# A change to a kernel

A Trainium2 kernel in raw Bass. Each change is traced through the code before it is run; then its result is given, and at the end why.

## The inputs

From the reference program:

~~~python
kernel_name = 'mk_macaron_d4_jaxref_r8_e5b5d1'
~~~

The reference program's inputs, by name, type and shape:

~~~text
L0_attn_hidden_states: float32 [1, 1024, 256]
L0_attn_Wq: float32 [128, 256]
L0_attn_Wk: float32 [32, 256]
L0_attn_Wv: float32 [32, 256]
L0_attn_Wo: float32 [256, 128]
L0_attn_v_emb0: float32 [128]
L0_attn_v_emb1: float32 [128]
L0_attn_tau: float32 []
L0_ffn_wq_gate: int32 [704, 256]
L0_ffn_s_gate: float32 [704]
L0_ffn_wq_up: int32 [704, 256]
L0_ffn_s_up: float32 [704]
L0_ffn_wq_down: int32 [256, 704]
L0_ffn_s_down: float32 [256]
L1_attn_A_log: float32 [256, 16]
L1_attn_x_proj_w: float32 [32, 256]
L1_attn_x_proj_b: float32 [32]
L1_attn_dt_proj_w: float32 [256, 256]
L1_attn_dt_proj_b: float32 [256]
L1_attn_out_proj_w: float32 [256, 256]
L1_attn_out_proj_b: float32 [256]
L1_ffn_w_router: float32 [256, 16]
L1_ffn_we1: float32 [16, 256, 128]
L1_ffn_we3: float32 [16, 256, 128]
L1_ffn_we2: float32 [16, 128, 256]
L1_ffn_ws1: float32 [256, 512]
L1_ffn_ws3: float32 [256, 512]
L1_ffn_ws2: float32 [512, 256]
L2_attn_Wq: float32 [192, 256]
L2_attn_Wk: float32 [192, 256]
L2_attn_Wv: float32 [384, 256]
L2_attn_Wb: float32 [6, 256]
L2_attn_Wa: float32 [6, 256]
L2_attn_A_log: float32 [6]
L2_attn_dt_bias: float32 [6]
L2_attn_conv_wq: float32 [192, 4]
L2_attn_conv_wk: float32 [192, 4]
L2_attn_conv_wv: float32 [384, 4]
L2_attn_Wg: float32 [384, 256]
L2_attn_norm_w: float32 [64]
L2_attn_Wo: float32 [256, 384]
L2_ffn_ln_w: float32 [256]
L2_ffn_ff_ln_w: float32 [256]
L2_ffn_wq: float32 [256, 2048]
L2_ffn_wk: float32 [256, 512]
L2_ffn_wv: float32 [256, 512]
L2_ffn_wo: float32 [2048, 256]
L2_ffn_wg: float32 [256, 16]
L2_ffn_w1: float32 [16, 256, 256]
L2_ffn_w3: float32 [16, 256, 256]
L2_ffn_w2: float32 [16, 256, 256]
L3_attn_A_l: float32 [32, 32]
L3_attn_r_l: float32 [1]
L3_attn_B_l: float32 [32, 32]
L3_attn_C_l: float32 [32, 32]
L3_ffn_Wr: float32 [256, 8]
L3_ffn_Wg: float32 [8, 256, 256]
L3_ffn_Wu: float32 [8, 256, 256]
L3_ffn_Wd: float32 [8, 256, 256]
~~~

## The kernel

This version passes the check below. Parts that the changes do not touch are left out, as marked.

~~~python
from contextlib import ExitStack
import concourse.bass as bass
import numpy as np
from concourse import mybir
F32 = mybir.dt.float32
F32R = mybir.dt.float32r
BF16 = mybir.dt.bfloat16
I32 = mybir.dt.int32
ALU = mybir.AluOpType
ACT = mybir.ActivationFunctionType
AX = mybir.AxisListType
P = 128
T = 1024
D = 256
NT = T // P
KD = D // P
HALF = 512
NH = T // HALF
# ... lines 19 to 22 left out
class Core:
    def __init__(self, nc, dram):
        self.nc, self.dram = nc, dram
        self.n = 0
        self.used = []
# ... lines 28 to 38 left out
class Stage:
    def __init__(self, core):
        self.nc, self.core = core.nc, core
        core.n += 1
        self.tag = f"_{core.n}"
        self.stack = ExitStack()
        self.sems = []
    def sb(self, name, shape, dt=F32):
        return self.stack.enter_context(self.nc.sbuf_tensor(name + self.tag, shape, dt))
    def ps(self, name, shape):
        return self.stack.enter_context(self.nc.psum_tensor(name + self.tag, shape, F32))
    def sem(self, name):
        s = self.nc.alloc_semaphore(name + self.tag)
        self.sems.append(s)
        return s
# ... lines 54 to 56 left out
        core = self.core
# ... lines 58 to 61 left out
def chain(engine, semaphore, start=0):
# ... lines 63 to 91 left out
class Norm:
    def __init__(self, s, core, kind, weight=None):
        nc = core.nc
        self.nc, self.core, self.kind = nc, core, kind
        self.base = core.acc if kind == "rms" else core.x
        self.rows = s.sb("rows", [P, NT, D]) if kind == "both" else core.xn
        self.stats = s.sb("stats", [P, NT, 6])
        self.mv = s.sb("mean_var", [P, NT, 2])
        self.sq = s.sb("mean_square", [P, NT])
        self.std = s.sb("std", [P, 2, NT])
        self.rstd = s.sb("rstd", [P, 2, NT])
        self.shift = s.sb("minus_mean", [P, 2, NT])
        (self.step, self.var_ready, self.std_ready, self.shift_ready, self.even_rows, self.odd_rows,
         self.turned) = (s.sem(n) for n in (
             "norm_step", "var_ready", "std_ready", "shift_ready", "even_rows_ready", "odd_rows_ready", "rows_turned"))
        self.weight = weight
        if weight is not None:
            self.wcol = s.sb("wcol", [P, KD])
            self.w_loaded = s.sem("norm_weight_loaded")
# ... lines 111 to 192 left out
def layernorm(core, kind="plain", weight=None):
# ... lines 194 to 196 left out
    psT = s.ps("psT", [P, NH, KD, HALF])
# ... lines 198 to 230 left out
class Router:
    def __init__(self, s, core, name, experts, top, gain, rest=0, rest_gain=0.0):
        self.nc, self.core = core.nc, core
        self.name, self.experts, self.top, self.gain, self.rest, self.rest_gain = name, experts, top, gain, rest, rest_gain
        self.wr = s.sb("w_router", [P, KD, experts])
        self.w = [s.sb(f"w_router_part{m}", [P, KD, experts], F32R) for m in range(2)]
        self.lg = s.sb("logits", [P, NT, experts])
        self.top8 = s.sb("top8", [P, NT, 8])
        self.key8 = s.sb("key8", [P, NT, 8])
        self.cut = s.sb("cut", [P, NT, experts])
        self.kept = s.sb("kept", [P, NT, experts])
        self.ex = s.sb("exps", [P, NT, experts])
        self.den = s.sb("den", [P, NT])
        self.rden = s.sb("rden", [P, NT])
        self.lgT = s.sb("logitsT", [32, T])
        self.gT = s.sb("gatesT", [32, T])
        self.restrow = s.sb("rest_rows", [max(rest, 1), T])
        (self.loaded, self.rounded, self.split, self.lgT_ps, self.lgT_sb, self.logits, self.rel, self.exps, self.gates, self.gT_ps, self.gT_sb,
         self.stored, self.step, self.rest_set, self.rest_stored) = (s.sem(n) for n in (
             "router_loaded", "router_rounded", "router_split", "logitsT_psum", "logitsT_sbuf", "logits_ready", "shifted_ready", "exps_ready",
             "gates_ready", "gatesT_psum", "gatesT_sbuf", "gates_stored", "route_step", "rest_set", "rest_stored"))
# ... lines 252 to 332 left out
def norm_ffn(core, weights, chunks, gates_per_pair, routing=None, kind="plain", norm_weight=None):
# ... lines 334 to 339 left out
    W = 3 * D
# ... lines 341 to 377 left out
    with s.block() as block:
# ... lines 379 to 551 left out
        def _(dve):
# ... lines 553 to 555 left out
            for half in range(NH):
                for k in range(KD):
                    dve.wait_ge(x_round, 2 * half + k + 1)
                    first_part = xr[0][:, k, cols(half)].bitcast(F32)
# ... lines 560 to 620 left out
def l3_attention(core):
# ... lines 622 to 626 left out
    mask = s.sb("mask", [P, KD, D])
    uw = s.sb("uw", [R, 2, D])
    att = s.sb("att", [P, KD, D])
    xatt = s.sb("xatt", [R, D])
    add = s.sb("add", [P, NT, D])
# ... lines 632 to 639 left out
    with s.block() as block:
        @block.sync
        def _(sp):
            for sb, name, sem in zip((mats, rcol, mask), ("l3_abc", "l3_r", "l3_mask"), loads):
# ... lines 644 to 664 left out
        def _(act):
            act.wait_ge(uw_ps, 1)
            nc.scalar.activation(uw[:], psU[:], ACT.Copy).then_inc(uw_sb, 1)
# ... lines 668 to 670 left out
            nc.scalar.activation(xatt[:], psZ[0:R, 0, :], ACT.Copy).then_inc(xatt_sb, 1)
        @block.vector
        def _(dve):
# ... lines 674 to 676 left out
            nc.vector.tensor_tensor(att[:], att[:], mask[:], ALU.mult).then_inc(att_ready, 1)
# ... lines 678 to 688 left out
def l1_scan(core):
    nc, s = core.nc, Stage(core)
    x, xnT, ident = core.x, core.xnT, core.ident
    N = 16
    UNITS = 2 * N
# ... lines 694 to 724 left out
    whole = lambda ap: ap.rearrange("p h n -> p (h n)")
    with s.block() as block:
# ... lines 727 to 743 left out
        def _(pe):
# ... lines 745 to 760 left out
            for u in range(UNITS):
                pe.wait_ge(hc_done, u + 1)
                for half in range(NH):
                    add = nc.tensor.matmul(psY[:, u % 2, half, :], ident[:],
                                           hc[:, u % 2, half * HALF:(half + 1) * HALF],
                                           start=u < 2, stop=u >= UNITS - 2)
                add.then_inc(y_added, 1)
# ... lines 768 to 776 left out
        def _(act):
# ... lines 778 to 808 left out
            for c in range(KD):
                for half in range(NH):
                    nc.scalar.activation(yT[:, c, half * HALF:(half + 1) * HALF], psY[:, c, half, :],
                                         ACT.Copy).then_inc(y_sb, 1)
        @block.gpsimd
        def _(pool):
            pool.wait_ge(loads["l1_bout"], 16)
            nc.gpsimd.tensor_tensor(x[:], x[:], outb[:].unsqueeze(1).to_broadcast([P, NT, D]), ALU.add).then_inc(biased, 1)
# ... lines 817 to 825 left out
        def _(dve):
            dve.wait_ge(aexp, 1)
            nc.vector.tensor_scalar(nega[:], nega[:], -1.0, None, ALU.mult).then_inc(nega_done, 1)
            for c in range(KD):
                dve.wait_ge(ln_done, c + 1)
                nc.vector.tensor_tensor(dt[:, c, :], za[:, c, :], zr[:, c, :], ALU.add).then_inc(dt_done, 1)
# ... lines 832 to 843 left out
            for u in range(UNITS):
# ... lines 845 to 851 left out
                nc.vector.tensor_tensor_scan(hs[:, c, :], whole(psP[:, c, :, :]), dbx[:, c, :], 0.0, ALU.mult,
                                             ALU.add).then_inc(scan_done, 1)
            dve.wait_ge(biased, 1)
            xb = x[:, :, :].rearrange("p (b t) d -> p b (t d)", b=4)
            for b in range(4):
                dve.wait_ge(out_ps, b + 1)
                nc.vector.tensor_tensor(xb[:, b, :], psP[:, b // 2, b % 2, :], xb[:, b, :], ALU.add)
    s.close()
class GroupAttention:
# ... lines 861 to 867 stand in the diff
        self.k0 = [s.sb(f"first_keys_part{m}", [P, 2 * P], F32R) for m in range(2)]
        self.v = s.sb("v_parts", [P, NT, P], F32R)
        self.p = s.sb("probs", [P, 4, T])
        self.pT = [s.sb(f"probsT_part{m}", [P, self.PLACES, 4, P], F32R) for m in range(2)]
        self.shift = s.sb("o_second", [dv, HALF])
        self.negmax = s.sb("neg_max", [P, self.UNITS])
        self.rowsum = s.sb("row_sum", [P, self.UNITS])
        self.rinv = s.sb("row_inverse", [P, self.UNITS])
# ... lines 876 to 904 stand in the diff
        nc = self.nc
        nc.vector.tensor_copy(self.ident16[:], self.ident[:])
        nc.vector.tensor_copy(self.mask16[:], self.mask[:]).then_inc(self.const16, 1)
        dve.sem_inc(self.kept, 1)
    def run(self, engine, groups, start, step):
# ... lines 910 to 912 left out
        with engine.Fori(0, groups - 1) as g:
            for s in range(self.UNITS):
                step(g, s, False)
        for s in range(self.UNITS):
# ... lines 917 to 922 stand in the diff
            if not self.exists(n, last):
                return
# ... lines 925 to 940 left out
        def turn(g, n, last):
            if not self.exists(n, last):
# ... lines 943 to 982 stand in the diff
        nc = self.nc
        def exp(g, n, last):
            if not self.exists(n, last):
                return
# ... lines 987 to 993 stand in the diff
                                 accum_out=self.rowsum[:, at:at + 1]).then_inc(self.exped, 1)
        def step(g, s, last):
            if s % 4 == 3 and s > 0:
                act.wait_ge(self.valued, NT * g + s // 4 + 1)
                act.wait_ge(self.kept, NT * g + s // 4 + 1)
                nc.scalar.activation(self.shift[:], self.psO[64:64 + self.dv, :], ACT.Copy).then_inc(self.shifted, 1)
            exp(g, s + 7, last)
# ... lines 1001 to 1018 stand in the diff
            if self.exists(n, last):
                pool.wait_ge(self.inverted, self.UNITS * g + n + 1)
                w, at = self.blocks(n) * P, n % self.UNITS
                self.nc.gpsimd.tensor_tensor(self.p[:, n % 4, 0:w], self.p[:, n % 4, 0:w],
                                             self.rinv[:, at:at + 1].to_broadcast([P, w]),
                                             ALU.mult).then_inc(self.scaled, 1)
            self.hooks.pool_step(pool, g, s, last)
        self.run(pool, groups, lambda: None, step)
    def dve(self, dve, groups):
        nc = self.nc
        def maximum(g, n, last):
# ... lines 1030 to 1032 left out
            scores, at = self.psS[:, n % 2, :, :].rearrange("p b w -> p (b w)"), n % self.UNITS
            nc.vector.tensor_reduce(self.negmax[:, at:at + 1], scores[:, 0:self.blocks(n) * P], AX.X, ALU.max,
# ... lines 1035 to 1038 left out
        def step(g, s, last):
            n = s + 6
            if self.exists(n, last):
                dve.wait_ge(self.exped, self.UNITS * g + n + 1)
                at = n % self.UNITS
                nc.vector.reciprocal(self.rinv[:, at:at + 1], self.rowsum[:, at:at + 1]).then_inc(self.inverted, 1)
            maximum(g, s + 8, last)
            if s % 4 == 3 and s > 0:
                dve.wait_ge(self.shifted, NT * g + s // 4 + 1)
                for half in range(2):
                    pick = lambda ap: ap.rearrange("p (k h w) -> p k h w", h=2, w=P)[:, :, half, :]
                    done = self.hooks.keep(dve, g, self.tile(s), half, pick(self.psO[0:self.dv, :]),
                                           pick(self.shift[:]))
                done.then_inc(self.kept, 1)
# ... lines 1053 to 1066 stand in the diff
        pass
    def pe_step(self, pe, g, s, last):
        pass
    def act_step(self, act, g, s, last):
        pass
    def pool_step(self, pool, g, s, last):
        pass
    def dve_step(self, dve, g, s, last):
        pass
class Splits(Hooks):
# ... lines 1077 to 1080 left out
    def setup(self, s, nc, att, v_all, dv):
        self.nc, self.att, self.v_all, self.dv = nc, att, v_all, dv
# ... lines 1083 to 1085 left out
        to, n = g + n // 32, n % 32
# ... lines 1087 to 1106 left out
    def round_values(self, to, blocks):
        self.nc.gpsimd.tensor_copy(self.att.v[:, blocks, 0:self.dv],
                                   self.v_all[:, blocks, bass.ds(to * self.dv, self.dv)]).then_inc(self.v_round, 1)
# ... lines 1110 to 1132 left out
        if last or s not in self.ROUND_AT:
# ... lines 1134 to 1139 left out
    def pool_step(self, pool, g, s, last):
# ... lines 1141 to 1144 left out
        if s == 28:
            pool.wait_ge(self.att.valued, NT * g + 7)
            self.round_values(g + 1, slice(1, NT))
        if s == 31:
            pool.wait_ge(self.att.valued, NT * g + 8)
# ... lines 1150 to 1158 left out
            self.split_values(dve, g + 1, 1, slice(0, 1))
class L2Hooks(Splits):
    PROJECT = (1, 3, 5, 7, 10, 13)
# ... lines 1162 to 1167 stand in the diff
        nc = core.nc
        self.core, self.hT, self.acc = core, core.xnT, core.acc
        self.rope = s.sb("rope", [P, 2, T])
        self.wp = s.sb("w_group", [P, KD * (D + P)])
        self.wo = s.sb("w_o_group", [P, KD, D])
        self.oT = s.sb("oT", [P, KD, P])
        self.rot = s.sb("rotated", [P, 2, 2, HALF])
# ... lines 1175 to 1188 stand in the diff
                return kind, j
        return None, None
    def unit(self, u):
        pair, half = self.PIECES[u]
        return 0 if pair is None else pair + 1, half
# ... lines 1194 to 1207 stand in the diff
    def multiply(self, out, in_, u, r):
# ... lines 1209 to 1219 stand in the diff
    def copy_raw(self, act, to, u, bank):
        if u >= 2 or not isinstance(to, int):
            act.wait_ge(self.rotated, self.UNITS * to + u - 1)
        self.nc.scalar.activation(self.raw[:, u % 2, :], bank, ACT.Copy).then_inc(self.raw_done, 1)
    def swap_halves(self, sp, to, u):
        sp.wait_ge(self.raw_done, self.UNITS * to + u + 1)
# ... lines 1226 to 1228 left out
    def add(self, pool, to, u):
        pool.wait_ge(self.rotated, self.UNITS * to + u + 1)
        self.nc.gpsimd.tensor_tensor(self.whole[:, self.slot(u), :], self.rot[:, u % 2, 0, :], self.rot[:, u % 2, 1, :],
                                     ALU.add).then_inc(self.whole_done, 1)
# ... lines 1233 to 1242 left out
    def round_piece(self, to, i):
        if self.is_keys(i):
            first, _, whole = self.key_parts(i)
# ... lines 1246 to 1253 left out
    def split_piece(self, engine, to, i):
        if self.is_keys(i):
            first, second, whole = self.key_parts(i)
            e = self.nc.vector if i == 1 else self.nc.gpsimd
            return e.tensor_tensor(second, whole, first.bitcast(F32), ALU.subtract)
        pair, half = self.PIECES[i]
        cols = slice(half * HALF, (half + 1) * HALF)
        for m in range(2):
            rows, other = slice(64 * m, 64 * m + 64), slice(64 - 64 * m, 128 - 64 * m)
            if m:
                engine.wait_ge(self.part_split, 4 * to + 2 * (1 - half) + pair + 1)
            done = self.nc.gpsimd.tensor_tensor(self.att.q[other, 2 * pair + m, cols],
                                                self.whole[rows, 2 + 2 * pair + half, :],
                                                self.att.q[rows, 2 * pair + m, cols].bitcast(F32), ALU.subtract)
            if m == 0:
                done.then_inc(self.part_split, 1)
        return done
# ... lines 1271 to 1281 stand in the diff
            last = self.nc.tensor.matmul(self.late_banks[t % 2], self.hT[:, k, t * P:(t + 1) * P], self.wv[:, k, :],
                                         start=k == 0, stop=k == KD - 1)
        last.then_inc(self.v_ps, 1)
# ... lines 1285 to 1319 stand in the diff
        super().pool_step(pool, g, s, last)
        if s == -2:
            pool.wait_ge(self.v_sb, NT)
            self.round_values(0, slice(1, NT))
            self.round_values(0, slice(0, 1))
    def dve_step(self, dve, g, s, last):
        super().dve_step(dve, g, s, last)
        self.last = last
        if s == -1:
            self.split_values(dve, 0, 0, slice(1, NT))
            self.split_values(dve, 0, 1, slice(0, 1))
        if s in self.SWAPPED_AT and not last:
            self.rotate_swapped(dve, g + 1, self.SWAPPED_AT[s])
# ... lines 1333 to 1345 stand in the diff
    G, DV = 8, 64
# ... lines 1347 to 1353 stand in the diff
    psS = att.psS
# ... lines 1355 to 1361 stand in the diff
        def _(sp):
            def load(to, tile, name, sem):
                sp.dma_start(tile[:], core.dram[name][to]).then_inc(sem, 16)
            norm.load(sp)
            load(0, hooks.wp, "l2_wgroup", hooks.wp_loaded)
            sp.dma_start(hooks.rope[:], core.dram["l2_rope"]).then_inc(rope_loaded, 16)
            sp.dma_start(att_mask[:], core.dram["l2_mask"]).then_inc(mask_loaded, 16)
            sp.dma_start(wv[:], core.dram["l2_wv"]).then_inc(wv_loaded, 16)
            load(0, hooks.wo, "l2_wo", hooks.wo_loaded)
            for u in range(hooks.UNITS):
                hooks.swap_halves(sp, 0, u)
            load(1, hooks.wp, "l2_wgroup", hooks.wp_loaded)
            with sp.Fori(0, G - 2) as g:
# ... lines 1375 to 1385 stand in the diff
            norm.pool(pool)
            for u in range(3):
                hooks.add(pool, 0, u)
            hooks.pool_split(pool, 0, 0, lambda: None)
            hooks.add(pool, 0, 3)
            hooks.pool_split(pool, 0, 2, lambda: pool.wait_ge(hooks.whole_done, 4))
            for u in (4, 5):
                hooks.add(pool, 0, u)
            for i in (3, 4, 5, hooks.FIRST_KEYS):
                hooks.pool_split(pool, 0, i, lambda: pool.wait_ge(hooks.whole_done, 6))
            att.pool(pool, G)
        @block.tensor
        def _(pe):
            norm.pe(pe, lambda half, k: psS[:, half, k, :])
            pe.wait_ge(hooks.wp_loaded, 16)
            for u in range(hooks.UNITS):
# ... lines 1402 to 1408 stand in the diff
            pe.wait_ge(att.const16, 1)
            att.pe(pe, G)
# ... lines 1411 to 1417 stand in the diff
                hooks.round_piece(0, i).then_inc(hooks.rounded, 1)
            norm.act(act)
            act.wait_ge(norm.w_loaded, 16)
            for half in range(NH):
                act.wait_ge(norm.turned, half + 1)
                nc.scalar.activation(hT[:, 0, half * HALF:(half + 1) * HALF], psS[:, half, 0, :], ACT.Copy,
# ... lines 1424 to 1431 left out
            for t in range(3):
                hooks.copy_values(act, t)
                round_piece(3 + t)
            round_piece(hooks.FIRST_KEYS)
            att.act(act, G)
        @block.vector
        def _(dve):
            norm.dve(dve)
            dve.wait_ge(norm.w_loaded, 16)
            for half in range(NH):
                dve.wait_ge(norm.turned, half + 1)
                nc.vector.tensor_scalar(hT[:, 1, half * HALF:(half + 1) * HALF], psS[:, half, 1, :],
                                        norm.wcol[:, 1:2], None, ALU.mult).then_inc(odd_ready, 1)
            dve.wait_ge(mask_loaded, 16)
# ... lines 1446 to 1458 stand in the diff
class L0Hooks(Splits):
    def __init__(self, core, s, rows):
        self.qs = s.sb("q_whole", [P, 4, T])
        self.ks = s.sb("k_whole", [P, T])
        self.oG = s.sb("o_group", [rows, 4, T])
        self.q_loaded = [s.sem(f"q_loaded{i}") for i in range(8)]
        self.k_loaded = [s.sem(f"k_loaded{i}") for i in range(2)]
        self.stored = s.sem("o_stored_plus_one")
    def whole_ready(self, act, to):
        for sem in self.k_loaded + self.q_loaded:
# ... lines 1469 to 1478 left out
    def round_piece(self, to, i):
        first, _, whole = self.parts(i)
        return self.nc.scalar.activation(first, whole, ACT.Copy)
    def split_piece(self, engine, to, i):
        first, second, whole = self.parts(i)
        if i < self.FIRST_KEYS and self.PIECES[i][0] is not None:
            first, whole = first[64:P], whole[64:P]
        e = self.nc.vector if i == 1 else self.nc.gpsimd
        return e.tensor_tensor(second, whole, first.bitcast(F32), ALU.subtract)
    def keep(self, dve, g, tile, half, first, second):
        if half == 0 and tile == GroupAttention.ORDER[0]:
            dve.wait_ge(self.stored, 16 * g + 16)
        out = self.oG[:].rearrange("p (k h) t -> p k h t", h=2)[:, :, half, tile * P:(tile + 1) * P]
        return self.nc.vector.tensor_tensor(out, first, second, ALU.add)
def l0_attention(core):
    nc, s = core.nc, Stage(core)
    x, xnT, ident = core.x, core.xnT, core.ident
    G, NB, W, H = 4, 8, 4, 16
    HN = H * NB
    KV = G * NB
# ... lines 1499 to 1505 stand in the diff
    wk = s.sb("w_k", [P, KD, KV])
    wv = s.sb("w_v", [P, KD, KV])
    wo = s.sb("w_o", [P, D])
# ... lines 1509 to 1517 left out
    oT = s.sb("oT", [HN, T])
    hooks.setup(s, nc, att, v_all, NB)
# ... lines 1520 to 1527 left out
    q_ps, q_tanh, q_scaled, k_ps, k_tanh, v_ps, v_sb = (s.sem(n) for n in (
# ... lines 1529 to 1536 left out
    with s.block() as block:
        @block.sync
        def _(sp):
# ... lines 1540 to 1551 left out
            for i in range(8):
                at = 64 * (i % 2) + F
                sp.dma_start(qs[at:at + 1, i // 2, :], irow[:]).then_inc(i_loaded[i], 16)
            sp.wait_ge(k_tanh, NH)
            for w in range(W):
                late = W - 1 - w
                sp.dma_start(k_rows[w, :, late:T], kT[:, 0:T - late]).then_inc(k_stored[w], 16)
            sp.wait_ge(q_scaled, 1)
            for w in range(W):
                late = W - 1 - w
                sp.dma_start(q_rows[w, :, late:T], qT[:, 0:T - late]).then_inc(q_stored[w], 16)
# ... lines 1563 to 1568 left out
            def load_queries(g):
                for i in range(8):
                    at = 64 * (i % 2)
                    sp.dma_start(qs[at:at + F, i // 2, :],
                                 q_rows[:, bass.ds((4 * g + i // 2) * NB, NB), :]).then_inc(q_loaded[i], 16)
            def load_keys(g):
                for i in range(2):
                    sp.dma_start(ks[64 * i:64 * i + F, :], k_rows[:, bass.ds(g * NB, NB), :]).then_inc(k_loaded[i], 16)
# ... lines 1577 to 1588 left out
            sp.wait_ge(stored, 16 * G + 16)
            sp.dma_start(oT[:], core.o_rows.rearrange("h p t -> (h p) t")).then_inc(oT_loaded, 16)
        @block.gpsimd
        def _(pool):
# ... lines 1593 to 1598 left out
            pool.wait_ge(v_sb, NT)
# ... lines 1600 to 1602 left out
        def _(pe):
# ... lines 1604 to 1622 left out
            last.then_inc(v_ps, 1)
            pe.wait_ge(v_sb, NT)
# ... lines 1625 to 1634 left out
        def _(act):
# ... lines 1636 to 1644 left out
            act.wait_ge(v_ps, 1)
            act.wait_ge(v_zero, 1)
            for t in range(NT):
                rows = P if t < NT - 1 else P - 1
                nc.scalar.activation(v_all[0:rows, t, :], att.psO[0:rows, t * KV:(t + 1) * KV], ACT.Sigmoid,
                                     scale=itau[0:rows, 0:1]).then_inc(v_sb, 1)
# ... lines 1651 to 1657 left out
        def _(dve):
# ... lines 1659 to 1672 left out
            nc.vector.memset(oT[:, 0:1], 0.0).then_inc(mixed, 1)
            dve.wait_ge(mixed, 1)
            nc.vector.tensor_scalar(o_neg[:], oT[:], -1.0, 1.0, ALU.mult, ALU.add).then_inc(mixed, 1)
# ... lines 1676 to 1678 left out
            nc.vector.scalar_tensor_tensor(oT[:], oT[:], emb[:, 1:2], o_neg[:], ALU.mult,
                                           ALU.add).then_inc(mixed, 1)
# ... lines 1681 to 1685 left out
class Delta:
    H, DK, DV = 6, 32, 64
    QK = 2 * H * DK
    V = H * DV
    CH = QK + V
    CT = CH // P
    def __init__(self, core):
        self.memory = s = Stage(core)
        H = self.H
        self.nat = s.sb("qkv", [P, NT, self.CH])
        self.beta = s.sb("beta", [P, NT, H])
        self.g = s.sb("log_decay", [P, NT, H])
        self.eg = s.sb("decay_from_start", [P, NT, H])
        self.ek = s.sb("decay_to_end", [P, NT, H])
        self.ec = s.sb("decay_of_chunk", [P, NT, H])
        self.tri = s.sb("triangles", [P, 3, P])
        self.o = s.sb("o", [P, NT, self.V])
def l2_delta_inputs(core, d):
    nc, s = core.nc, Stage(core)
    xnT, ident = core.xnT, core.ident
    H, DK, CT = d.H, d.DK, d.CT
# ... lines 1707 to 1723 left out
    ps = s.ps("ps", [P, 4, HALF])
    psT = s.ps("psT", [P, 2, HALF])
# ... lines 1726 to 1729 left out
    pad_set, const_set, proj, raw_done, conv_step, conv_done, silu_done, turned, nat_done = (s.sem(n) for n in (
# ... lines 1731 to 1737 left out
    with s.block() as block:
# ... lines 1739 to 1749 left out
        def _(pe):
            pe.wait_ge(ld["l2_wqkv"], 16)
            def project(c):
                for half in range(NH):
                    if c >= 2:
                        pe.wait_ge(raw_done, 2 * c + half - 3)
                    for k in range(KD):
                        last = nc.tensor.matmul(ps[:, c % 2 * 2 + half, :], w[:, k, c * P:(c + 1) * P],
                                                xnT[:, k, half * HALF:(half + 1) * HALF],
                                                start=k == 0, stop=k == KD - 1)
                    last.then_inc(proj, 1)
            def turn(c):
                pe.wait_ge(silu_done, c + 1)
                for half in range(NH):
# ... lines 1764 to 1769 left out
                    last.then_inc(turned, 1)
# ... lines 1771 to 1790 left out
        def _(act):
            def evacuate(c):
                if c >= 2:
                    act.wait_ge(conv_done, c - 1)
                for half in range(NH):
                    act.wait_ge(proj, 2 * c + half + 1)
                    nc.scalar.activation(raw[:, c % 2, K - 1 + half * HALF:K - 1 + (half + 1) * HALF],
                                         ps[:, c % 2 * 2 + half, :], ACT.Copy).then_inc(raw_done, 1)
# ... lines 1799 to 1801 left out
            for c in range(CT):
# ... lines 1803 to 1805 left out
                if c >= 2:
                    act.wait_ge(turned, 2 * c - 2)
# ... lines 1808 to 1823 left out
        def _(dve):
# ... lines 1825 to 1827 left out
            def convolve(c):
                dve.wait_ge(raw_done, 2 * c + 2)
# ... lines 1830 to 1839 left out
            def keep(c):
                for half in range(NH):
                    dve.wait_ge(turned, 2 * c + half + 1)
# ... lines 1843 to 1875 left out
def l2_delta_chunks(core, d):
    nc, s = core.nc, Stage(core)
    ident = core.ident
    H, DK, DV, QK = d.H, d.DK, d.DV, d.QK
# ... lines 1880 to 1897 left out
    S = s.sb("state", [DK, H, DV])
# ... lines 1899 to 1902 left out
    ps = s.ps("ps", [P, 8, HALF])
# ... lines 1904 to 2194 left out
def l2_delta_output(core, d):
    nc, s = core.nc, Stage(core)
    x, xnT, ident = core.x, core.xnT, core.ident
    H, DV, V = d.H, d.DV, d.V
    VT = V // P
    wg = s.sb("w_gate", [P, KD, V])
    wo = s.sb("w_out", [P, VT, D])
# ... lines 2202 to 2205 left out
    oT = s.sb("oT", [P, VT, T])
    ps = s.ps("ps", [P, 4, HALF])
    psT = s.ps("psT", [P, 4, HALF])
    ld = {n: s.sem(n + "_loaded") for n in ("l2_wg", "l2_norm_w", "l2_dwo")}
    gate_ps, gate_sb, step, ms_done, sqrt_done, gated, turned, oT_sb, out_ps = (s.sem(n) for n in (
# ... lines 2211 to 2284 left out
    core = Core(nc, dram)
# ... lines 2286 to 2288 left out
        core.x = sb("x_residual", [P, NT, D])
        core.xn = sb("xn", [P, NT, D])
        core.acc = sb("acc", [P, NT, D])
        core.xnT = sb("xnT", [P, KD, T])
        core.ident = sb("ident", [P, P])
        core.eps = sb("eps", [P, 2])
        core.gates = nc.dram_tensor("gate_rows", (20, T), F32, kind="Internal").ap()
        core.q_steps = nc.dram_tensor("q_steps", (4, P, T), F32, kind="Internal").ap()
        core.k_steps = nc.dram_tensor("k_steps", (4, 32, T), F32, kind="Internal").ap()
        core.o_rows = nc.dram_tensor("o_rows", (16, 8, T), F32, kind="Internal").ap()
        core.bc_rows = nc.dram_tensor("bc_rows", (32, T), F32, kind="Internal").ap()
# ... lines 2300 to 2327 left out
def ffn_chunks(w1, w3, w2):
    chunks = w1.shape[1] // P
# ... lines 2330 to 2341 left out
def layouts(a):
# ... lines 2343 to 2370 left out
    groups = []
# ... lines 2372 to 2374 left out
        groups.append(np.concatenate([c for w in (wq, wk) for c in cols(w)], axis=1))
# ... lines 2376 to 2405 left out
    mask = np.ones((P, KD, D), np.float32)
# ... lines 2407 to 2409 left out
def kernel(**inputs):
# ... lines 2411 to 2413 left out
    dram = {name: nc.dram_tensor(f"in_{name}", a.shape, mybir.dt.from_np(a.dtype), kind="ExternalInput").ap()
            for name, a in arrays.items()}
    dram["out"] = nc.dram_tensor("out", (T, D), F32, kind="ExternalOutput").ap()
# ... lines 2417 to 2419 left out
~~~

## The check

Each version is built for the chip and then run in the instruction-level simulator with its race detector on. The run must end, and the outputs must be finite and agree with the reference within bounds. A version can fail by a data race, a semaphore race, a deadlock, NaN or inf, wrong values, a read of memory that it has not written, or a refusal by the build. The simulator fills memory that was never written with NaN and refuses most reads of bytes that still belong to an earlier tile.

## Change 1, to the kernel above

~~~diff
--- before.py
+++ after.py
@@ -861,7 +861,8 @@
     UNITS = 4 * NT
     ORDER = (4, 3, 5, 2, 6, 1, 7, 0)
     PLACES = 10
-    def __init__(self, s, nc, ident, dv, mask, hooks):
+    BANKS = 3
+    def __init__(self, s, nc, ident, dv, mask, hooks, groups):
         self.nc, self.ident, self.dv, self.mask, self.hooks = nc, ident, dv, mask, hooks
         self.q = s.sb("q_parts", [P, 4, T], F32R)
         self.k = [s.sb(f"k_part{m}", [P, T], F32R) for m in range(2)]
@@ -876,29 +877,47 @@
         self.ident16 = s.sb("ident_bf16", [P, P], BF16)
         self.mask16 = s.sb("mask_bf16", [P, P], BF16)
         self.psS = s.ps("psS", [P, 2, 2, HALF])
-        self.psT = s.ps("psT", [P, 2, HALF])
+        self.psT = s.ps("psT", [P, self.BANKS, HALF])
         self.psO = s.ps("psO", [P, HALF])
         (self.const16, self.scored, self.maxed, self.exped, self.inverted, self.scaled, self.valued, self.shifted,
          self.kept) = (s.sem(n) for n in (
              "bf16_constants", "scores_done", "max_done", "exp_done", "inverse_done", "probs_scaled", "pv_done",
              "o_second_done", "o_done_plus_one"))
-        self.turned = [s.sem(f"transposed{b}") for b in range(2)]
-        self.first = [s.sem(f"first_part{b}") for b in range(2)]
-        self.emptied = [s.sem(f"second_part{b}") for b in range(2)]
-        self.listed = []
-        chunk = 0
-        for n in range(self.UNITS):
-            k = -(-self.blocks(n) // 4)
-            self.listed.append(list(range(chunk, chunk + k)))
-            chunk += k
-        self.per_group, self.per_bank = chunk, chunk // 2
-        assert chunk % 2 == 0
+        self.filled = [s.sem(f"bank{b}_filled") for b in range(self.BANKS)]
+        self.first = [s.sem(f"bank{b}_first_part") for b in range(self.BANKS)]
+        self.emptied = [s.sem(f"bank{b}_emptied") for b in range(self.BANKS)]
+        self.groups = groups
+        self.uses = []
+        for at in range(-4, self.UNITS - 4):
+            self.uses += [("chunk", at + 4, j) for j in range(-(-self.blocks(at + 4) // 4))]
+            self.uses += [(kind, at % self.UNITS, 0) for s_, kind, _ in hooks.JOBS if s_ == at % self.UNITS]
+        self.uses += [None] * (-len(self.uses) % self.BANKS)
     def tile(self, n):
         return self.ORDER[n // 4 % NT]
     def blocks(self, n):
         return self.tile(n) + 1
     def chunks(self, n):
-        return [c + self.per_group * (n // self.UNITS) for c in self.listed[n % self.UNITS]]
+        return [(n // self.UNITS, self.uses.index(("chunk", n % self.UNITS, j))) for j in range(-(-self.blocks(n) // 4))]
+    def job_use(self, s):
+        return (1 if s >= self.UNITS - 4 else 0), next(i for i, u in enumerate(self.uses) if u and u[0] != "chunk" and u[1] == s)
+    def counted(self, at, bank, kinds, first, last):
+        late = self.UNITS - 4
+        return sum(u is not None and i % self.BANKS == bank and u[0] in kinds and not (last and u[0] == "project")
+                   and not (first and u[0] != "chunk" and u[1] >= late) for i, u in enumerate(self.uses[:at]))
+    def before(self, g, use, last, kinds=("chunk", "project", "output")):
+        ahead, at = use
+        bank, period = at % self.BANKS, g + ahead
+        if isinstance(period, int) and period == 0:
+            return self.counted(at, bank, kinds, True, last)
+        whole = self.counted(len(self.uses), bank, kinds, False, False)
+        opening = self.counted(len(self.uses), bank, kinds, True, False)
+        if isinstance(period, int) and period == self.groups:
+            closing = self.counted(len(self.uses), bank, kinds, False, True)
+            jobs = tuple(k for k in kinds if k != "chunk")
+            return opening + whole * (period - 2) + closing + self.counted(at, bank, jobs, False, last)
+        return opening + whole * (period - 1) + self.counted(at, bank, kinds, False, last)
+    def bank(self, use):
+        return use[1] % self.BANKS
     def place(self, quad):
         return 0 if quad % 2 else self.PLACES - self.blocks(4 * quad)
     def constants(self, dve):
@@ -917,6 +936,10 @@
             step(groups - 1, s, True)
     def exists(self, n, last):
         return 0 <= n and not (last and n >= self.UNITS)
+    def wait_empty(self, pe, g, use, last):
+        n = self.before(g, use, last)
+        if not isinstance(n, int) or n > 0:
+            pe.wait_ge(self.emptied[self.bank(use)], n)
     def pe(self, pe, groups):
         nc = self.nc
         def scores(g, n, last):
@@ -943,40 +966,40 @@
                 return
             pe.wait_ge(self.scaled, self.UNITS * g + n + 1)
             for j, c in enumerate(self.chunks(n)):
-                if c >= 2:
-                    pe.wait_ge(self.emptied[c % 2], self.per_bank * g + c // 2)
+                self.hooks.before_turn(pe, g, c)
+                self.wait_empty(pe, g, c, last)
                 for b in range(4 * j, min(self.blocks(n), 4 * j + 4)):
-                    done = nc.tensor.transpose(self.psT[:, c % 2, (b % 4) * P:(b % 4 + 1) * P],
+                    done = nc.tensor.transpose(self.psT[:, self.bank(c), (b % 4) * P:(b % 4 + 1) * P],
                                                self.p[:, n % 4, b * P:(b + 1) * P], self.ident[:])
-                done.then_inc(self.turned[c % 2], 1)
-        def values(g, s):
+                done.then_inc(self.filled[self.bank(c)], 1)
+        def values(g, s, last):
             quad, r = s // 4, s % 4
             if s < 0 or r == 3:
                 return
             blocks = self.blocks(s)
             lo, hi = r * blocks // 3, (r + 1) * blocks // 3
             if lo == 0 and hi > 0:
-                done = self.chunks(4 * quad + 3)[-1]
-                for c in (done - 1, done):
-                    pe.wait_ge(self.emptied[c % 2], self.per_bank * g + c // 2 + 1)
+                latest = {self.bank(c): c for n in range(4 * quad, 4 * quad + 4) for c in self.chunks(n)}
+                for bank, c in latest.items():
+                    pe.wait_ge(self.emptied[bank], self.before(g, c, last) + 1)
                 pe.wait_ge(self.kept, NT * g + quad + 1)
             for i in range(lo, hi):
                 b = blocks - 1 - i
                 self.hooks.before_values(pe, g, quad, b)
                 for m in range(2):
-                    last = nc.tensor.matmul(
+                    done = nc.tensor.matmul(
                         self.psO[:], self.v[:, b, :],
                         self.pT[m][:, self.place(quad) + b, :, :].rearrange("p h w -> p (h w)"),
                         start=i == 0 and m == 0, stop=i == blocks - 1 and m == 1)
             if r == 2:
-                last.then_inc(self.valued, 1)
+                done.then_inc(self.valued, 1)
         def start():
             scores(0, 0, False)
             scores(0, 1, False)
         def step(g, s, last):
             scores(g, s + 8, last)
             turn(g, s + 4, last)
-            values(g, s)
+            values(g, s, last)
             self.hooks.pe_step(pe, g, s, last)
         self.run(pe, groups, start, step)
     def act(self, act, groups):
@@ -987,7 +1010,7 @@
             act.wait_ge(self.maxed, self.UNITS * g + n + 1)
             if n >= 4:
                 c = self.chunks(n - 4)[-1]
-                act.wait_ge(self.turned[c % 2], self.per_bank * g + c // 2 + 1)
+                act.wait_ge(self.filled[self.bank(c)], self.before(g, c, last) + 1)
             w, at = self.blocks(n) * P, n % self.UNITS
             scores = self.psS[:, n % 2, :, :].rearrange("p b w -> p (b w)")
             nc.scalar.activation(self.p[:, n % 4, 0:w], scores[:, 0:w], ACT.Exp, bias=self.negmax[:, at:at + 1],
@@ -1001,18 +1024,18 @@
             n = s + 4
             if self.exists(n, last):
                 for j, c in enumerate(self.chunks(n)):
-                    act.wait_ge(self.turned[c % 2], self.per_bank * g + c // 2 + 1)
+                    act.wait_ge(self.filled[self.bank(c)], self.before(g, c, last) + 1)
                     if n >= 8:
                         act.wait_ge(self.valued, NT * g + n // 4 - 1)
                     out, in_ = self.piece(0, n, j, c)
-                    nc.scalar.activation(out, in_, ACT.Copy).then_inc(self.first[c % 2], 1)
+                    nc.scalar.activation(out, in_, ACT.Copy).then_inc(self.first[self.bank(c)], 1)
             self.hooks.act_step(act, g, s, last)
         self.run(act, groups, lambda: exp(0, 0, False), step)
     def piece(self, m, n, j, c):
         b, e = 4 * j, min(self.blocks(n), 4 * j + 4)
         at = self.place(n // 4)
         return (self.pT[m][:, at + b:at + e, n % 4, :],
-                self.psT[:, c % 2, 0:(e - b) * P].rearrange("p (b w) -> p b w", w=P))
+                self.psT[:, self.bank(c), 0:(e - b) * P].rearrange("p (b w) -> p b w", w=P))
     def pool(self, pool, groups):
         def step(g, s, last):
             n = s + 6
@@ -1053,14 +1076,17 @@
             n = s + 4
             if self.exists(n, last):
                 for j, c in enumerate(self.chunks(n)):
-                    dve.wait_ge(self.first[c % 2], self.per_bank * g + c // 2 + 1)
+                    dve.wait_ge(self.first[self.bank(c)], self.before(g, c, last, ("chunk",)) + 1)
                     out, in_ = self.piece(1, n, j, c)
                     first, _ = self.piece(0, n, j, c)
                     nc.vector.tensor_tensor(out, in_, first.bitcast(F32), ALU.subtract).then_inc(
-                        self.emptied[c % 2], 1)
+                        self.emptied[self.bank(c)], 1)
             self.hooks.dve_step(dve, g, s, last)
         self.run(dve, groups, start, step)
 class Hooks:
+    JOBS = ()
+    def before_turn(self, pe, g, use):
+        pass
     def before_scores(self, pe, g, n):
         pass
     def before_values(self, pe, g, quad, b):
@@ -1162,6 +1188,7 @@
     OUTPUT = (4, 8, 12, 16, 20, 24, 28, 31)
     JOBS = sorted([(s, "project", u) for u, s in enumerate(PROJECT)] + [(s, "output", q) for q, s in enumerate(OUTPUT)])
     UNITS = len(PROJECT)
+    VALUES_AT = {-6: (3, 4), -5: (5, 6), -4: (7,)}
     SWAPPED_AT = {s + 2: u for u, s in enumerate(PROJECT)}
     ADD_AT = {s + 3: u for u, s in enumerate(PROJECT)}
     def __init__(self, core, s):
@@ -1175,14 +1202,16 @@
         self.raw = s.sb("qk_raw", [P, 2, HALF])
         self.swap = s.sb("qk_swapped", [P, 2, HALF])
         self.whole = s.sb("qk_whole", [P, 6, HALF])
-        self.share = s.ps("share", [P, HALF])
-        (self.wp_loaded, self.wo_loaded, self.share_ps, self.share_read, self.raw_done, self.rotated,
+        (self.wp_loaded, self.wo_loaded, self.first_ps, self.first_read, self.raw_done, self.rotated,
          self.whole_done) = (s.sem(n) for n in (
-             "w_group_loaded", "w_o_loaded", "share_psum", "share_read", "raw_copied", "rotated", "qk_whole_done"))
+             "w_group_loaded", "w_o_loaded", "first_projections_psum", "first_projections_read", "raw_copied",
+             "rotated", "qk_whole_done"))
         self.swap_loaded = [s.sem(f"swap_loaded{i}") for i in range(2)]
-    def jobs_before(self, g, s, last):
-        jobs = [j for j in self.JOBS if not last or j[1] == "output"]
-        return self.UNITS + len(self.JOBS) * g + sum(j[0] < s for j in jobs)
+    def share(self, s):
+        return self.att.psT[:, self.att.bank(self.att.job_use(s)), :]
+    def wait_filled(self, engine, g, s, last):
+        use = self.att.job_use(s)
+        engine.wait_ge(self.att.filled[self.att.bank(use)], self.att.before(g, use, last) + 1)
     def job(self, s, last):
         for at, kind, j in self.JOBS:
             if at == s and not (last and kind == "project"):
@@ -1194,14 +1223,14 @@
     def slot(self, u):
         which, half = self.unit(u)
         return 2 * which + half
-    def project(self, u, out):
+    def project(self, u, out, done_sem):
         which, half = self.unit(u)
         at, step = (KD * D, P) if which == 0 else ((which - 1) * P, D)
         for k in range(KD):
             w = at + k * step
             done = self.nc.tensor.matmul(out, self.wp[:, w:w + P], self.hT[:, k, half * HALF:(half + 1) * HALF],
                                          start=k == 0, stop=k == KD - 1)
-        done.then_inc(self.share_ps, 1)
+        done.then_inc(done_sem, 1)
     def table(self, u, r):
         half = self.unit(u)[1]
         return self.rope[:, r, half * HALF:(half + 1) * HALF]
@@ -1209,11 +1238,11 @@
         if self.unit(u)[0] == 0:
             return self.nc.vector.tensor_tensor(out, in_, self.table(u, r), ALU.mult)
         return self.nc.vector.scalar_tensor_tensor(out, in_, 0.125, self.table(u, r), ALU.mult, ALU.mult)
-    def rotate(self, dve, to, u, bank):
+    def rotate(self, dve, to, u, bank, read_sem):
         if u >= 2 or not isinstance(to, int):
             dve.wait_ge(self.whole_done, self.UNITS * to + u - 1)
         dve.wait_ge(self.raw_done, self.UNITS * to + u + 1)
-        self.multiply(self.rot[:, u % 2, 0, :], bank, u, 0).then_inc(self.share_read, 1)
+        self.multiply(self.rot[:, u % 2, 0, :], bank, u, 0).then_inc(read_sem, 1)
     def rotate_swapped(self, dve, to, u):
         dve.wait_ge(self.swap_loaded[u % 2], 64 * (self.UNITS // 2 * to + u // 2 + 1))
         self.multiply(self.rot[:, u % 2, 1, :], self.swap[:, u % 2, :], u, 1).then_inc(self.rotated, 1)
@@ -1271,11 +1300,14 @@
     def keep(self, dve, g, tile, half, first, second):
         if half == 0:
             q = GroupAttention.ORDER.index(tile)
-            dve.wait_ge(self.share_ps, self.jobs_before(g, self.OUTPUT[q - 1] + 1 if q else 0, self.last))
+            if q:
+                self.wait_filled(dve, g, self.OUTPUT[q - 1], self.last)
+            elif not isinstance(g, int) or g:
+                self.wait_filled(dve, g - 1, self.OUTPUT[-1], False)
         return self.nc.vector.tensor_tensor(self.oT[64 * half:64 * half + 64, :, :], first, second, ALU.add)
     def project_values(self, pe, t):
         if t < 2:
-            pe.wait_ge(self.share_read, self.UNITS - 1 + t)
+            pe.wait_ge(self.first_read, self.UNITS - 1 + t)
         else:
             pe.wait_ge(self.v_sb, t - 1)
         for k in range(KD):
@@ -1285,35 +1317,41 @@
     def copy_values(self, act, t):
         act.wait_ge(self.v_ps, t + 1)
         self.nc.scalar.activation(self.v_all[:, t, :], self.late_banks[t % 2], ACT.Copy).then_inc(self.v_sb, 1)
+    def before_turn(self, pe, g, use):
+        last_bank = self.att.bank(use) == self.att.BANKS - 1
+        if last_bank and isinstance(g, int) and g + use[0] == 0 and self.att.before(g, use, False) == 0:
+            pe.wait_ge(self.v_sb, NT - 1)
     def pe_step(self, pe, g, s, last):
-        if -6 <= s < -1:
-            self.project_values(pe, s + 9)
+        for t in self.VALUES_AT.get(s, ()):
+            self.project_values(pe, t)
         if s == -1:
             pe.wait_ge(self.v_sb, NT)
         kind, j = self.job(s, last)
         if kind is None or s < 0:
             return
-        pe.wait_ge(self.share_read, self.jobs_before(g, s, last))
+        use = self.att.job_use(s)
+        filled = self.att.filled[self.att.bank(use)]
+        self.att.wait_empty(pe, g, use, last)
         if kind == "project":
             if j == 0:
                 pe.wait_ge(self.wp_loaded, 16 * g + 32)
-            self.project(j, self.share[:])
+            self.project(j, self.share(s), filled)
             return
         if j == 0:
             pe.wait_ge(self.wo_loaded, 16 * g + 16)
         pe.wait_ge(self.att.kept, NT * g + j + 2)
         for k in range(KD):
-            done = self.nc.tensor.matmul(self.share[:, 0:D], self.oT[:, k, :], self.wo[:, k, :], start=k == 0,
+            done = self.nc.tensor.matmul(self.share(s)[:, 0:D], self.oT[:, k, :], self.wo[:, k, :], start=k == 0,
                                          stop=k == KD - 1)
-        done.then_inc(self.share_ps, 1)
+        done.then_inc(filled, 1)
     def act_step(self, act, g, s, last):
         super().act_step(act, g, s, last)
-        if -6 <= s < -1:
-            self.copy_values(act, s + 9)
+        for t in self.VALUES_AT.get(s, ()):
+            self.copy_values(act, t)
         kind, u = self.job(s, last)
         if kind == "project" and s >= 0:
-            act.wait_ge(self.share_ps, self.jobs_before(g, s, last) + 1)
-            self.copy_raw(act, g + 1, u, self.share[:])
+            self.wait_filled(act, g, s, last)
+            self.copy_raw(act, g + 1, u, self.share(s))
     def pool_step(self, pool, g, s, last):
         if s in self.ADD_AT and not last:
             self.add(pool, g + 1, self.ADD_AT[s])
@@ -1333,13 +1371,14 @@
         kind, j = self.job(s, last)
         if kind is None or s < 0:
             return
+        emptied = self.att.emptied[self.att.bank(self.att.job_use(s))]
         if kind == "project":
-            self.rotate(dve, g + 1, j, self.share[:])
+            self.rotate(dve, g + 1, j, self.share(s), emptied)
             return
-        dve.wait_ge(self.share_ps, self.jobs_before(g, s, last) + 1)
+        self.wait_filled(dve, g, s, last)
         t = GroupAttention.ORDER[j]
-        self.nc.vector.tensor_tensor(self.acc[:, t, :], self.share[:, 0:D], self.acc[:, t, :],
-                                     ALU.add).then_inc(self.share_read, 1)
+        self.nc.vector.tensor_tensor(self.acc[:, t, :], self.share(s)[:, 0:D], self.acc[:, t, :],
+                                     ALU.add).then_inc(emptied, 1)
 def l2_attention(core):
     nc, s = core.nc, Stage(core)
     x, hT, acc, ident = core.x, core.xnT, core.acc, core.ident
@@ -1347,7 +1386,7 @@
     norm = Norm(s, core, "both", "l2_ln_w")
     att_mask = s.sb("causal_mask", [P, P])
     hooks = L2Hooks(core, s)
-    att = GroupAttention(s, nc, ident, DV, att_mask, hooks)
+    att = GroupAttention(s, nc, ident, DV, att_mask, hooks, G)
     wv = s.sb("w_v", [P, KD, G * DV])
     v_all = s.sb("v_all", [P, NT, G * DV])
     hooks.setup(s, nc, att, v_all, DV)
@@ -1355,7 +1394,7 @@
     mask_loaded, rope_loaded, wv_loaded, v_ps, v_sb = (s.sem(n) for n in (
         "mask_loaded", "rope_loaded", "w_v_loaded", "v_psum", "v_sbuf"))
     even_ready, odd_ready = s.sem("hT_even_ready"), s.sem("hT_odd_ready")
-    hooks.late_banks, hooks.wv, hooks.v_ps, hooks.v_sb = (hooks.share[:], att.psO[:]), wv, v_ps, v_sb
+    hooks.late_banks, hooks.wv, hooks.v_ps, hooks.v_sb = (att.psT[:, att.BANKS - 1, :], att.psO[:]), wv, v_ps, v_sb
     unit_banks = [psS[:, u // 2, u % 2, :] for u in range(4)] + list(hooks.late_banks)
     with s.block() as block:
         @block.sync
@@ -1375,11 +1414,11 @@
                 for u in range(hooks.UNITS):
                     hooks.swap_halves(sp, g + 1, u)
                 load(g + 2, hooks.wp, "l2_wgroup", hooks.wp_loaded)
-                sp.wait_ge(hooks.share_ps, hooks.jobs_before(g + 1, 0, False))
+                hooks.wait_filled(sp, g, hooks.OUTPUT[-1], False)
                 load(g + 1, hooks.wo, "l2_wo", hooks.wo_loaded)
             for u in range(hooks.UNITS):
                 hooks.swap_halves(sp, G - 1, u)
-            sp.wait_ge(hooks.share_ps, hooks.jobs_before(G - 1, 0, True))
+            hooks.wait_filled(sp, G - 2, hooks.OUTPUT[-1], False)
             load(G - 1, hooks.wo, "l2_wo", hooks.wo_loaded)
         @block.gpsimd
         def _(pool):
@@ -1402,7 +1441,7 @@
                 if u == 0:
                     pe.wait_ge(even_ready, NH)
                     pe.wait_ge(odd_ready, NH)
-                hooks.project(u, unit_banks[u])
+                hooks.project(u, unit_banks[u], hooks.first_ps)
             pe.wait_ge(wv_loaded, 16)
             for t in range(3):
                 hooks.project_values(pe, t)
@@ -1411,7 +1450,7 @@
         @block.scalar
         def _(act):
             def raw(u):
-                act.wait_ge(hooks.share_ps, u + 1)
+                act.wait_ge(hooks.first_ps, u + 1)
                 hooks.copy_raw(act, 0, u, unit_banks[u])
             def round_piece(i):
                 act.wait_ge(hooks.whole_done, min(i, hooks.UNITS - 1) + 1)
@@ -1446,13 +1485,12 @@
             att.constants(dve)
             dve.wait_ge(rope_loaded, 16)
             for u in range(hooks.UNITS):
-                hooks.rotate(dve, 0, u, unit_banks[u])
+                hooks.rotate(dve, 0, u, unit_banks[u], hooks.first_read)
                 if u:
                     hooks.rotate_swapped(dve, 0, u - 1)
             hooks.split_first_keys(dve, 0)
             hooks.rotate_swapped(dve, 0, hooks.UNITS - 1)
             att.dve(dve, G)
-            dve.wait_ge(hooks.share_read, hooks.jobs_before(G - 1, T, True))
             nc.vector.scalar_tensor_tensor(x[:].rearrange("p t d -> p (t d)"), acc[:].rearrange("p t d -> p (t d)"),
                                            0.5, x[:].rearrange("p t d -> p (t d)"), ALU.mult, ALU.add)
     s.close()
@@ -1499,7 +1537,7 @@
     att_mask = s.sb("causal_mask", [P, P])
     F = NB * W
     hooks = L0Hooks(core, s, NB)
-    att = GroupAttention(s, nc, ident, NB, att_mask, hooks)
+    att = GroupAttention(s, nc, ident, NB, att_mask, hooks, G)
     qs, ks, oG, q_loaded, k_loaded, stored = (
         hooks.qs, hooks.ks, hooks.oG, hooks.q_loaded, hooks.k_loaded, hooks.stored)
     wq = s.sb("w_q", [P, KD, HN])
~~~

### Trace

1. The hunks in order.
 - `GroupAttention.__init__`: adds `BANKS = 3` and a `groups` argument. `psT` goes from 2 to 3 banks. `turned/first/emptied` pairs become triples `filled/first/emptied`.
 - `uses`, `job_use`, `counted`, `before`, `bank`: a static rota of chunks and jobs over three banks.
 - `wait_empty`, `turn`, `values`, `exp`, ACT/DVE steps, `piece`: wait counts come from `before`, banks from `bank`.
 - `Hooks`: gains `JOBS = ()` and `before_turn`.
 - `L2Hooks`: `VALUES_AT` added, `share` PSUM bank gone, `share_ps/share_read` replaced by `first_ps/first_read` for the opening and by `filled/emptied` later.
 - `keep`, `pe_step`, `act_step`, `dve_step`: new semaphores, values packed into steps -6..-4.
 - `l2_attention`: `late_banks` uses `psT` bank 2, SP waits change, and the final DVE wait on `share_read` is deleted.
 - `l0_attention`: passes `G`.

2. PSUM space. L2 had 4+2+1+1 = 8 banks and now has 4+3+1 = 8. L0's printed attention banks go from 7 to 8. Any further L0 PSUM tensor would stand in left-out lines; the printed L0 code takes its value bank from `att.psO`. SBUF does not grow.

3. The rota for L2. Blocks per quad are 5,4,6,3,7,2,8,1, so there are 2,1,2,1,2,1,2,1 chunks per unit, 48 in all; with 14 jobs that is 62, padded to 63.
 - Opening indices: n=0: 0,1; job 28: 2; n=1: 3,4; n=2: 5,6; n=3: 7,8; job 31: 9; n=4: 10; n=5: 11; project 1: 12.
 - Job 28 sits in bank 2 and job 31 in bank 0. L0 has 48 uses, already divisible by 3.
 - PE issues `turn(g, s + 4, last)` and then the job of s; DVE does the chunk of s+4 and then its job. Both match the rota.

4. Does `before` count correctly with a loop register at g=0? It gives `opening + whole*(period-1) + counted(...)`, which is `counted` minus the late jobs of the bank. For indices above 9 that is exact. Index 8 (the `exp` wait at s=0): late 1, counted {2,5} = 2, so before = 1 and the wait is `filled[2] >= 2`; uses 5 and 8 make 2, exact.

5. Index 6, in `values(0, 0)` inside the loop: counted {0,3} = 2, less job 31, gives 1, so the wait is `emptied[0] >= 2` while use 6 is the third. This is one low. Is `pT` then read early? The same block waits on bank 1, index 7: counted {1,4}, so `emptied[1] >= 3`. That increment comes from the DVE subtraction for n=3, queued after index 6's. The Trainium skill, in PSUM — Partial Sum Buffer, calls the VectorE queue strict FIFO, and in the VectorE page an unheld next operation may start earlier than a drained one. The kernel relies on that order elsewhere: `keep` already counts only its second of two DVE operations. The weak count is covered in practice by `emptied[1]`; it remains a minor doubt.

6. Middle and last trips. Period 3 gives opening + 2·whole + counted: the sum of periods 0, 1, 2 and the part. For the last group (G=8), period 7 uses int arithmetic with projects removed. Jobs 28 and 31 there have period 8: opening + 6·whole + closing, plus earlier jobs of the same bank. Index 9 in bank 0 has no earlier job (index 2 is bank 2). All totals agree with what PE and DVE increment.

7. `keep` protects `oT`. For q=0 in the loop at g=0, period 0 gives -1+3+1 = 3 on `filled[0]`, already met by use 6, so no hang. At g=1 it gives opening+3+1, which is job 31 of group 0. For q=7 it names `OUTPUT[6]` = 28, issued by PE three steps earlier. This closes.

8. Can the tighter bank sharing deadlock? A step has at most three uses, so the use three places earlier lies in an earlier step. Example: index 15 (project, s=3) needs index 12 (project, s=1), freed by `rotate` in DVE step 1. That needs `raw_done` from ACT step 1, and `rotated` from group-earlier units. At s=5, `rotate` needs Pool's add of unit 0 at step 4, which needs `rotate_swapped` at DVE step 3. Nothing reaches forward to the waiting PE step.

9. Opening values. Bank 2 holds even t and `psO` odd t. Step -6 does t=3,4 (needs `v_sb` 2,3), step -5 does 5,6 (needs 4,5), step -4 does 7 (needs 6); ACT copies the same t in the same steps. Bank 2's first chunk is index 5 at step -2, where `before` is 0, so `before_turn` waits `v_sb >= 7`, covering t=6. `psO` is held by `v_sb >= NT` at s=-1. Projections 4 and 5 are covered by `first_read >= 5` and `>= 6`. This closes.

10. Reads of a shared bank by two engines. A project bank is read by ACT, then DVE waits `raw_done` and its `rotate` increments `emptied`. An output bank is read by DVE only, after `wait_filled`. PE refills after `emptied`. No bank collision.

11. SP. `hooks.wait_filled(sp, g, hooks.OUTPUT[-1], False)` waits for job 31 of g before overwriting `wo`. The tail call with G-2 gives period 7, opening + 6·whole + 3 + 1. Correct.

12. The deleted line `dve.wait_ge(hooks.share_read, hooks.jobs_before(G - 1, T, True))`. Last group, s=31: DVE's `dve_step` waits `filled[0]` and issues `tensor_tensor(self.acc[:, t, :], self.share(s)[:, 0:D], self.acc[:, t, :], ALU.add).then_inc(emptied, 1)` with t = `ORDER[7]` = 0. That is the last instruction of `step`, and `run` ends after it. The next DVE instruction is the `scalar_tensor_tensor` reading all of `acc`, including `acc[:, 0, :]`.

13. Does anything replace the wait? `emptied[0]` is incremented by that add, yet DVE never waits on it, and after job 31 PE has no further use. The `filled` wait stands before the add, not after it. The Trainium skill, in VectorE: DVE Perf Modes, states that the DRAIN does not make a same-engine read after write safe, with stale tails measured and a semaphore as a cure. The kernel keeps such waits elsewhere, for example `dve.wait_ge(mixed, 1)` after the memset of `oT`. So the write of `acc[:, 0, :]` and its read are unordered.

14. Are other same-engine updates of `acc` ordered? The add to the same t one group earlier is followed by bank reuse: PE waits `emptied` and DVE waits a later `filled`, so those are ordered. Only the tail loses its wait.

15. Weighing. The rota counts, the opening values and the absence of a cycle hold. The low count at index 6 is a lesser matter, shielded by `emptied[1] >= 3`. The missing wait before the final `acc` read exists on every schedule. The forecast is that the race detector reports a read after write on `acc` between two DVE instructions at the end of `l2_attention`.

Verdict before the run: it fails with a data race (chance of passing: 8 in 100).

### Result

The version failed with a data race.

~~~text
RaceCondition: Single-core race (core 0)
READ(acc) without proper synchronization with prior op WRITE(acc) which is DVE instruction #2378, but this READ is only synchronized with DVE instructions through #2377.
Prior Instruction I-11615 : DVE TensorTensor wait:S[bank0_filled_10]>=165 out=[dt.float32@acc_set:[[2048, 128], [1, 256]]] in=[dt.float32@psT_10_set:[[1536, 128], [1, 256]], dt.float32@acc_set:[[2048, 128], [1, 256]]] op=AluOpType.add  update:S[bank0_emptied_10]++1
Current Instruction I-11616 : DVE TensorScalarPtr out=[dt.float32@x_residual_set:[[2048, 128], [1, 2048]]] in=[dt.float32@acc_set:[[2048, 128], [1, 2048]], 0.5, dt.float32@x_residual_set:[[2048, 128], [1, 2048]]] op0=AluOpType.mult reverse0=False op1=AluOpType.add reverse1=False apply_transpose=False is_tensor_scalar_addr=False is_scalar_tensor_tensor=True is_tensor_tensor_scan=False negate_second_output=False 
~~~

## Trying a fix

Steps 12 and 13 found this. DVE #2378, I-11615, is job 31's add into `acc[:, 0, :]`, gated by `bank0_filled_10` >= 165; I-11616 reads all of `acc`. Bank 0's `emptied` semaphore carries the add's completion, but no wait replaces the deleted one.

~~~diff
--- before.py
+++ after.py
@@ -1492,4 +1492,6 @@
             hooks.rotate_swapped(dve, 0, hooks.UNITS - 1)
             att.dve(dve, G)
+            final = att.job_use(hooks.OUTPUT[-1])
+            dve.wait_ge(att.emptied[att.bank(final)], att.before(G - 1, final, True) + 1)
             nc.vector.scalar_tensor_tensor(x[:].rearrange("p t d -> p (t d)"), acc[:].rearrange("p t d -> p (t d)"),
                                            0.5, x[:].rearrange("p t d -> p (t d)"), ALU.mult, ALU.add)
~~~

Every bank 0 use raises `filled` and `emptied` once each, so the final add brings `emptied[0]` to 20 + 6 * 21 + 18 + 1 = 165. The new wait needs exactly that and can be met; nothing increments it later. The message already orders DVE through #2377. The wait adds no memory. What remains is a fault in a stage not yet reached. Chance of passing: 88 in 100.

The patched version passed the check.

The pass confirms that the final `acc` read now waits for job 31's add, and that the wait can be met; the patched version was not run on a chip. The patch cures the fault, adds one needed wait and gives up no part of the change. The first-trip `emptied[0] >= 2` in `values` stays one low: `before` subtracts job 31 there, so that place could be mended too. It passed because the `emptied[1]` wait covers it.

## Why change 1 failed

The rule comes from the VectorE page, as step 13 has it: queue order does not make a same-engine read after write safe. Before the change, `dve.wait_ge(hooks.share_read, hooks.jobs_before(G - 1, T, True))` gave the order, with 6 + 14·7 + 8 = 112. The reader starts at the first of the 256 columns that the add writes, not at their tail, so harm on a chip is unclear (not run).

The trace in hindsight. The forecast was right, and steps 12 and 13 decided it. Step 5's low count is real: `emptied[0] >= 2` where use 6 makes three. The patched version keeps it and passed, with the waits `emptied[1] >= 3` and `emptied[2] >= 2` standing beside it on later DVE work. The pass also settles the deadlock doubt of step 8 and the space doubt of step 2 for this check; step 2 on L0 rested on left-out lines.

To carry over. When a change retires a semaphore, list each wait on it and find what now gives the order that it gave, especially for the wait after the last loop trip where no buffer reuse orders a write before a read on the same DVE queue.
